# A change to a kernel

A Trainium2 kernel in raw Bass. Each change is traced through the code before it is run; then its result is given, and at the end why.

## The inputs

From the reference program:

~~~python
kernel_name = 'mk_seq_postln_d1_jaxref_r4_b7ea01'
_drawn_inputs = setup_inputs
def setup_inputs(seed: int=0):
    np.random.seed(seed)
    _w = jnp.asarray
    def _L0_attn_setup():
        import jax, jax.numpy as jnp
        import numpy as np
        key = jax.random.key(seed)
        k1, k2, k3 = jax.random.split(key, 3)
        B, S, D, N = (2, 512, 256, 16)
        H = D // N
        x = jax.random.normal(k1, (B, S, D), dtype=jnp.float32)
        W_qkv = jax.random.normal(k2, (N, D, 3 * H), dtype=jnp.float32) / np.sqrt(D).astype(np.float32)
        W_out = jax.random.normal(k3, (N, H, D), dtype=jnp.float32) / np.sqrt(D).astype(np.float32)
        return {'x': x, 'W_qkv': W_qkv, 'W_out': W_out}
    _L0_attn_in = _L0_attn_setup()
    def _L0_ffn_setup():
        import jax, jax.numpy as jnp
        import numpy as np
        B, S, D = (4, 512, 256)
        P = 9
        DM = D // 4
        EPS = 1e-05
        def _mix(x, mix_kernel):
            xp = jnp.pad(x, ((0, 0), (1, 1), (0, 0)))
            return mix_kernel[0] * xp[:, :-2] + mix_kernel[1] * xp[:, 1:-1] + mix_kernel[2] * xp[:, 2:]
        def _layernorm(h, gamma, beta):
            mu = jnp.mean(h, axis=-1, keepdims=True)
            var = jnp.var(h, axis=-1, keepdims=True)
            return (h - mu) * jax.lax.rsqrt(var + EPS) * gamma + beta
        key = jax.random.key(seed)
        ks = jax.random.split(key, 12)
        sc_in = 1.0 / np.sqrt(D)
        sc_mid = 1.0 / np.sqrt(DM)
        return {'x': jax.random.normal(ks[0], (B, S, D), dtype=jnp.float32), 'mix_kernel': jax.random.normal(ks[1], (3, D), dtype=jnp.float32) * 0.5, 'W1': jax.random.normal(ks[2], (P, D, DM), dtype=jnp.float32) * sc_in, 'b1': jnp.zeros((P, DM), dtype=jnp.float32), 'W2': jax.random.normal(ks[3], (P, DM, D), dtype=jnp.float32) * sc_mid, 'b2': jnp.zeros((P, D), dtype=jnp.float32), 'Wo1': jax.random.normal(ks[4], (D, DM), dtype=jnp.float32) * sc_in, 'bo1': jnp.zeros((DM,), dtype=jnp.float32), 'Wo2': jax.random.normal(ks[5], (DM, P), dtype=jnp.float32) * sc_mid, 'bo2': jnp.zeros((P,), dtype=jnp.float32), 'gamma': jnp.ones((D,), dtype=jnp.float32), 'beta': jnp.zeros((D,), dtype=jnp.float32)}
    _L0_ffn_in = _L0_ffn_setup()
    _d = {'L0_attn_x': _L0_attn_in['x'], 'L0_attn_W_qkv': _L0_attn_in['W_qkv'], 'L0_attn_W_out': _L0_attn_in['W_out'], 'L0_ffn_mix_kernel': _L0_ffn_in['mix_kernel'], 'L0_ffn_W1': _L0_ffn_in['W1'], 'L0_ffn_b1': _L0_ffn_in['b1'], 'L0_ffn_W2': _L0_ffn_in['W2'], 'L0_ffn_b2': _L0_ffn_in['b2'], 'L0_ffn_Wo1': _L0_ffn_in['Wo1'], 'L0_ffn_bo1': _L0_ffn_in['bo1'], 'L0_ffn_Wo2': _L0_ffn_in['Wo2'], 'L0_ffn_bo2': _L0_ffn_in['bo2'], 'L0_ffn_gamma': _L0_ffn_in['gamma'], 'L0_ffn_beta': _L0_ffn_in['beta']}
    _x0 = _d['L0_attn_x']
    _d['L0_attn_x'] = jax.random.normal(jax.random.fold_in(jax.random.key(seed), 1), (8, 1024, 256), dtype=_x0.dtype)
    del _x0
    return _d
def setup_inputs(seed=0):
    import zlib
    import numpy as np
    out = dict(_drawn_inputs(seed))
    spreads = {'L0_ffn_b1': (0.0, 0.1),
     'L0_ffn_b2': (0.0, 0.1),
     'L0_ffn_bo1': (0.0, 0.1),
     'L0_ffn_bo2': (0.0, 0.1),
     'L0_ffn_gamma': (1.0, 0.2),
     'L0_ffn_beta': (0.0, 0.1)}
    factors = {}
    for name, (base, spread) in spreads.items():
        noise = np.random.default_rng([zlib.crc32(name.encode()), seed]).standard_normal(out[name].shape)
        drawn = base * np.exp(spread * noise) if base else spread * noise
        out[name] = jnp.asarray(drawn.astype(out[name].dtype))
    for name, factor in factors.items():
        out[name] = (out[name] * factor).astype(out[name].dtype)
    return out
~~~

## The kernel

This version passes the check below. Parts that the changes do not touch are left out, as marked.

~~~python
from contextlib import ExitStack
import concourse.bass as bass
from concourse import mybir
ALU = mybir.AluOpType
ACT = mybir.ActivationFunctionType
AX_X = mybir.AxisListType.X
F32 = mybir.dt.float32
BF16 = mybir.dt.bfloat16
P = 128
BATCH, SEQ, D = 8, 1024, 256
HEADS, HD = 16, 16
KC = D // P
TILES = SEQ // P
CHUNK = 512
CHUNKS = SEQ // CHUNK
CT = CHUNK // P
QUAD = 4
QUADS = HEADS // QUAD
SLOTS = BATCH * QUADS
PARTS = 3
TERMS = [(0, 0), (0, 1), (0, 2), (1, 0), (1, 1), (2, 0)]
TROWS = len(TERMS) * HD
MROWS = TROWS + PARTS
# ... lines 24 to 29 stand in the diff
VBLOCK = (0, 2, 3, 5)
RUNS = 64
LANES = P // HD
QI = SEQ // RUNS
SENDS = QUAD + 2
PATHS, DM = 9, 64
# ... lines 36 to 38 left out
UNITS = [((h,), qt) for qt in range(CT, TILES) for h in range(QUAD)]
UNITS += [(tuple(range(h, h + 2)), qt) for qt in (3, 2) for h in range(0, QUAD, 2)]
UNITS += [(tuple(range(QUAD)), 1)]
TURN = 2
UNITS.insert(TURN, (tuple(range(QUAD)), 0))
NU = len(UNITS)
RBANKS = 2
LOADS = 16 * (2 * len(TERMS) + 1)
AHEAD = 5
STEPS_IN = 8
def identity(eng, tile, done):
    eng.memset(tile[:, :], 0.0).then_inc(done, 1)
    eng.wait_ge(done, 1)
    eng.affine_select(out=tile[:, :], in_=tile[:, :], compare_op=ALU.not_equal, fill=1.0,
                      base=0, pattern=[[-1, P]], channel_multiplier=1).then_inc(done, 1)
# ... lines 54 to 58 left out
    qs, ks, vq, loaded = quads
# ... lines 60 to 65 left out
        dst, r, part = ((qs, 0, TERMS[i][0]), (ks, HEADS * HD, TERMS[i][1]))[d % 2]
# ... lines 67 to 72 left out
class Maxima:
    def __init__(self, nc, ctx, consts, quads):
        def sem(name):
            return ctx.enter_context(nc.semaphore(name))
        self.ident, self.ident16, self.mask16 = consts
        self.qs, self.ks = quads[0], quads[1]
# ... lines 79 to 84 stand in the diff
        self.max_split = sem("a_max_split")
        self.max_sent = sem("a_max_sent")
    def banks(self, unit, i):
        heads, qt = UNITS[i]
        width = (qt + 1) * P
        if qt == 0:
            tile = unit[:, 0, :].rearrange("p (n k) -> p n k", k=P)
            return [(tile, [(tile[:, n, :], h, 0) for n, h in enumerate(heads)])]
        if qt == 1:
            tiles = [unit[:, k, :].rearrange("p (n k) -> p n k", k=width) for k in range(RBANKS)]
# ... lines 95 to 112 stand in the diff
        for mask, products in self.banks(unit, i):
            for k, (out, h, s) in enumerate(products):
                wide = out.shape[1]
                last = pe.matmul(out, self.qs[0:TROWS, j, h, q], self.ks[0:TROWS, j, h, s:s + wide],
                                 start=k == 0, stop=mask is None)
            if mask is not None:
                n = mask.shape[1] if qt < 2 else 1
# ... lines 120 to 130 stand in the diff
    def split(self, dve, ps_x, v):
        mrow, mrest, max_split = self.mrow, self.mrest, self.max_split
        dve.wait_ge(self.max_t, v + 1)
        dve.wait_ge(self.max_sent, 16 * PARTS * v)
        dve.tensor_scalar(mrow[:, 0, :], ps_x, -1.0, None, ALU.mult).then_inc(max_split, 1)
        dve.wait_ge(max_split, 4 * v + 1)
        dve.scalar_tensor_tensor(out=mrest[:, :], in0=ps_x, scalar=-1.0, in1=mrow[:, 0, :],
                                 op0=ALU.mult, op1=ALU.subtract).then_inc(max_split, 1)
        dve.wait_ge(max_split, 4 * v + 2)
        dve.tensor_copy(mrow[:, 1, :], mrest[:, :]).then_inc(max_split, 1)
        dve.wait_ge(max_split, 4 * v + 3)
        dve.tensor_tensor(mrow[:, 2, :], mrest[:, :], mrow[:, 1, :], ALU.subtract)\
           .then_inc(max_split, 1)
# ... lines 144 to 148 left out
def project_stage(nc, x, w_qkv, qk_parts, v_rows, residual, maxima, weights, stored, head, x_in,
                  consts, quads):
    with ExitStack() as ctx:
        def sb(name, shape, dt):
            return ctx.enter_context(nc.sbuf_tensor(name, shape, dt))
        def pb(name, shape, dt):
            return ctx.enter_context(nc.psum_tensor(name, shape, dt))
        def sem(name):
            return ctx.enter_context(nc.semaphore(name))
        ident, ident16, mask16 = consts
        ks, vq, loaded = quads[1:]
        wout, load_weights, weights_loaded = weights
        parts_stored, v_stored = stored
# ... lines 162 to 167 stand in the diff
        wqk = sb("p_wqk", [P, KC, QKM, P], F32)
        x_rows = x_in[:, :, :].rearrange("p (c t) d -> p c t d", c=CHUNKS)
        x_t = sb("p_x_t", [P, CHUNKS, KC, CHUNK], F32)
        cuts = [0]
        for size in (CHUNKS * QKM * PARTS * CHUNK // 2, CHUNKS * QUADS * CT * QUAD * VW):
            cuts.append(cuts[-1] + size)
# ... lines 174 to 180 left out
        ps_m = pb("p_ps_m", [P, RBANKS, CHUNK], F32)
        ps_x = ps_m[0:QUAD * TILES, 1, 0:P]
# ... lines 183 to 198 left out
        lo_done = sem("p_lo_done")
        v_kept = sem("p_v_kept")
        sum_ones = sem("p_sum_ones")
# ... lines 202 to 207 stand in the diff
        def load_x(eng, b, c):
            eng.dma_start(x_rows[:, c, :, :],
                          x[b].rearrange("(t p) d -> p t d", p=P)[:, c * CT:(c + 1) * CT, :])\
               .then_inc(x_loaded[c], 16)
        with nc.Block() as block:
            @block.sync
            def _(sp):
# ... lines 215 to 228 left out
                def turn(b, last):
                    for c in range(CHUNKS):
                        if (b, c) == (BATCH - 1, CHUNKS - 1):
                            load_piece(sp, quads, qk_parts, v_rows, 0, *PLAN[b, c])
                        store(b, c)
                        if (b, c) in PLAN and (b, c) != (BATCH - 1, CHUNKS - 1):
# ... lines 235 to 245 stand in the diff
                for c in range(CHUNKS):
                    sp.wait_ge(parts_stored[c], 16 * QKM)
# ... lines 248 to 251 left out
            def _(pool):
                identity(pool, ident, ident_done)
                pool.memset(mask16[:, :, :], 0.0).then_inc(const_done, 1)
                pool.wait_ge(const_done, 1)
                pool.affine_select(out=mask16[:, :, :], in_=mask16[:, :, :], compare_op=ALU.is_ge, fill=NEG,
                                   base=0, pattern=[[0, QUAD], [-1, P]], channel_multiplier=1).then_inc(const_done, 1)
# ... lines 258 to 263 stand in the diff
                    pool.affine_select(out=wide, in_=wide, compare_op=ALU.is_ge, fill=0.0,
                                       base=0, pattern=[[-runs, HEADS], [0, HD]], channel_multiplier=1)\
                        .then_inc(wsum_cut, 1)
                    pool.wait_ge(wsum_cut, 1)
                    pool.affine_select(out=wide, in_=wide, compare_op=ALU.is_ge, fill=0.0,
                                       base=runs - 1, pattern=[[runs, HEADS], [0, HD]], channel_multiplier=-1)\
                        .then_inc(wsum_cut, 1)
                def turn(b):
                    for c in range(CHUNKS):
                        u = b * CHUNKS + c
                        pool.wait_ge(parts_stored[c], 16 * QKM * b)
                        for m in range(QKM):
                            pool.wait_ge(mid_done, u * QKM + m + 1)
# ... lines 277 to 302 stand in the diff
                            if not isinstance(u, int) or u:
                                dve.wait_ge(lo_done, (u - 1) * QKM + m + 1)
# ... lines 305 to 310 stand in the diff
                        unit(2)
                        remain(1)
                        unit(3)
                        unit(4)
                        unit(5)
                        remain(2)
# ... lines 317 to 332 stand in the diff
                def keep_x(b, c, k):
                    act.wait_ge(xt_made, KC * (b * CHUNKS + c) + k + 1)
                    act.activation(x_t[:, c, k, :], ps_t[:, :], ACT.Copy).then_inc(xt_kept, 1)
                    if k == KC - 1 and not (isinstance(b, int) and b == BATCH - 1):
                        load_x(act, b + 1, c)
# ... lines 338 to 343 left out
                def keep_v(u, c, r):
                    act.wait_ge(v_made, 2 * u + r + 1)
                    for k in range(2):
                        kept = act.activation(
                            v_sb[:, c, :, 2 * r:2 * r + 2, (3 * k + 1) * HD:(3 * k + 3) * HD],
                            ps_v[:, :, :].rearrange("p t (j k v) -> p j t k v", j=QUADS, k=2)[:, :, :, k, :],
                            ACT.Copy)
                    kept.then_inc(v_kept, 1)
                def turn(b, last):
# ... lines 353 to 359 stand in the diff
                        if ahead_of:
                            keep_x(*ahead_of, 0)
                        if not isinstance(u, int) or u:
# ... lines 363 to 379 left out
                        else:
                            high(u, c, 3)
                            middle(u, c, 2)
                            act.wait_ge(v_stored[c], 16 * b)
# ... lines 384 to 389 stand in the diff
                for qk in range(2):
# ... lines 391 to 399 stand in the diff
                pe.wait_ge(ident_done, 2)
                def transposes(b, c, k):
                    pe.wait_ge(x_loaded[c], 16 * b + 16)
                    if not isinstance(b, int) or b or c or k:
                        pe.wait_ge(xt_kept, KC * (b * CHUNKS + c) + k)
                    for t in range(CT):
                        ins = pe.transpose(ps_t[:, t * P:(t + 1) * P],
                                           x_rows[:, c, t, k * P:(k + 1) * P], ident[:, :])
                    ins.then_inc(xt_made, 1)
                def rows(v, i):
                    if not v and not i:
                        pe.wait_ge(loaded[0], LOADS)
                        pe.wait_ge(wsum_kept, 1)
                    else:
                        pe.wait_ge(maxima.rows_max, NU * v + i)
                    if v and i == 0:
                        pe.wait_ge(loaded[1], LOADS)
                    if v and i == TURN:
                        maxima.turn(pe, ps_x, 0)
                    if v and i == TURN + 1:
                        pe.wait_ge(maxima.max_split, 2)
                    maxima.rows(pe, ps_m[:, :, :], v, i)
                def turn(b, end):
                    for c in range(CHUNKS):
# ... lines 424 to 438 left out
                        def values(r):
                            if not isinstance(u, int) or u or r:
                                pe.wait_ge(v_kept, 2 * u + r)
                            for t in range(2):
                                for k in range(KC):
                                    s = (2 * r + t) * P
                                    last = pe.matmul(ps_v[:, t, :].rearrange("p (n h) -> p n h", h=HD),
# ... lines 446 to 452 stand in the diff
                        unit(0)
                        pe.wait_ge(xt_kept, KC * (u + 1))
                        product(0)
                        unit(1)
                        product(1)
                        unit(2)
# ... lines 459 to 475 left out
                def output_sums():
                    pe.wait_ge(weights_loaded, WEIGHT_DMAS)
                    pe.wait_ge(sum_ones, 1)
                    WC = HEADS * HD // P
                    for a in range(WC):
                        last_mm = pe.matmul(ps_m[:, 0, 0:D], ones, wout[:, a, :], start=(a == 0), stop=(a == WC - 1))
                    last_mm.then_inc(wsum_made, 1)
# ... lines 483 to 491 stand in the diff
        def sb(name, shape):
            return ctx.enter_context(nc.sbuf_tensor(name, shape, F32))
        def sem(name):
            return ctx.enter_context(nc.semaphore(name))
# ... lines 496 to 501 left out
        self.wsum = sb("a_wsum", [P, HD])
        self.sums = sb("a_sums", [P, P])
        self.inv = sb("a_inv", [P, 2, P])
        self.inv_in = sb("a_inv_in", [P, HEADS, TILES, QI])
        self.in_loaded = sem("a_in_loaded")
        self.aw_sb = sb("a_aw_sb", [P, TILES, D])
# ... lines 508 to 521 left out
        heads = self.heads_out[b].rearrange("s d -> (s d)").rearrange("(n h q) -> n h q", n=HEADS, h=HD)
# ... lines 523 to 545 left out
    def load_inputs(self, sp, b):
# ... lines 547 to 550 left out
        heads = self.heads_out[b].rearrange("s d -> (s d)").rearrange("(n h l q) -> l h n q", n=HEADS, h=HD, l=LANES)
        a_in = self.a_in[:, :, :].rearrange("p t d -> p (t d)").rearrange("p (n q) -> p n q", n=HEADS)
        for r in range(LANES):
            sp.dma_start(a_in[r * HD:(r + 1) * HD, :, :], heads[r]).then_inc(self.in_loaded, 16)
    def spread_inv(self, sp, b):
# ... lines 556 to 561 left out
        for r in range(LANES):
            sp.dma_start(self.inv_in[r * HD:(r + 1) * HD, :, :, :].rearrange("h n t i -> h n (t i)"),
                         spread[r].broadcast_to((HD, HEADS, P))).then_inc(self.inv_loaded, 16)
# ... lines 565 to 584 left out
class Head:
    def __init__(self, nc, ctx):
        def sb(name, shape):
            return ctx.enter_context(nc.sbuf_tensor(name, shape, F32))
        def sem(name):
            return ctx.enter_context(nc.semaphore(name))
        sizes = [TILES * D, TILES * D, KC * (SEQ + 2), KC * SEQ, KC * SEQ]
        self.space = sb("h_space", [P, sum(sizes)])
        ends = [sum(sizes[:i + 1]) for i in range(len(sizes))]
        aw, x1, x1_t, xm, mixa = (self.space[:, b - a:b] for a, b in zip(sizes, ends))
# ... lines 595 to 597 left out
        self.xm = xm.rearrange("p (k s) -> p k s", k=KC)
# ... lines 599 to 617 left out
    def load(self, sp, residual):
        sp.wait_ge(residual.aw_stored, 16 * (BATCH - 2))
        sp.dma_start(self.aw, residual.aw_rows[0].rearrange("(t p) d -> p t d", p=P)).then_inc(self.aw_loaded[0], 16)
    def constants(self, pool):
        pool.memset(self.half[:, :], -0.5).then_inc(self.const_made, 1)
        for k in range(KC):
            pool.memset(self.x1_t[:, k, 0:SEQ + 2:SEQ + 1], 0.0).then_inc(self.const_made, 1)
# ... lines 625 to 630 left out
    def normalize(self, dve):
# ... lines 632 to 641 left out
        dve.tensor_scalar(self.ve_a[:, :], self.mv_a[:, :, 1], EPS, None, ALU.add).then_inc(self.ve_done, 1)
# ... lines 643 to 648 left out
    def transposes(self, pe, bank, g, k, ident):
        pe.wait_ge(self.x1_done, g + 1)
        for t in range(CT):
            ins = pe.transpose(bank[:, t * P:(t + 1) * P], self.x1[:, g * CT + t, k * P:(k + 1) * P], ident[:, :])
        ins.then_inc(self.xt_made, 1)
    def mix(self, dve, banks, mixk):
# ... lines 655 to 659 left out
        for k in range(KC):
# ... lines 661 to 664 left out
            dve.scalar_tensor_tensor(out=self.mixa[:, k, :], in0=self.x1_t[:, k, 1:SEQ + 1],
                                     scalar=mixk[:, 1, k:k + 1], in1=self.mixa[:, k, :],
                                     op0=ALU.mult, op1=ALU.add).then_inc(self.chain, 1)
            dve.wait_ge(self.chain, 3 + k)
            dve.scalar_tensor_tensor(out=self.xm[:, k, :], in0=self.x1_t[:, k, 2:SEQ + 2],
                                     scalar=mixk[:, 2, k:k + 1], in1=self.mixa[:, k, :],
                                     op0=ALU.mult, op1=ALU.add).then_inc(self.xm_done, 1)
def attend_stage(nc, qk_parts, v_rows, residual, maxima, head, mixk, stored, consts, quads):
    with ExitStack() as ctx:
        def sb(name, shape, dt):
            return ctx.enter_context(nc.sbuf_tensor(name, shape, dt))
        def pb(name, shape, dt):
            return ctx.enter_context(nc.psum_tensor(name, shape, dt))
        def sem(name):
            return ctx.enter_context(nc.semaphore(name))
        ident, ident16, mask16 = consts
        qs, ks, vq, loaded = quads
# ... lines 682 to 694 stand in the diff
        probs = sb("a_probs", [P, PB, QUAD, CHUNK], F32)
        ps_s = pb("a_ps_s", [P, BANKS, CHUNK], F32)
# ... lines 697 to 711 stand in the diff
            return off, CHUNK - off
        with nc.Block() as block:
            @block.sync
            def _(sp):
                def turn(b, last):
                    for j in range(QUADS):
                        t = QUADS * b + j
                        later = not (isinstance(b, int) and b == 0)
                        if later or j:
                            before, jb = (b, j - 1) if j else (b - 1, QUADS - 1)
                            if not (last and j):
                                sp.wait_ge(pv_done, NST * t)
# ... lines 724 to 727 left out
                        if later and j == 1:
# ... lines 729 to 732 left out
                            if last:
                                head.load(sp, residual)
                        if later and j == 2:
                            residual.spread_inv(sp, b - 1)
                load_quad(sp, quads, qk_parts, v_rows, 0, QUADS - 1)
                for c in range(CHUNKS):
                    sp.wait_ge(stored[0][c], 16 * BATCH * 2 * HEADS * HD // P)
# ... lines 740 to 746 stand in the diff
            def _(pool):
                def turn(b, last):
                    for j in range(QUADS):
                        t = QUADS * b + j
                        for st, (c, kt) in enumerate(STEPS):
                            if kt < c * CT:
                                continue
                            pool.wait_ge(exps[1], 2 * (NST * t + st + 1))
                            pool.sem_inc(mask_turn, 1)
                            tile = probs[:, st % PB, :, 0:P]
                            pool.affine_select(out=tile, in_=tile, compare_op=ALU.is_ge, fill=0.0, base=0,
                                               pattern=[[0, QUAD], [1, P]], channel_multiplier=-1)\
# ... lines 759 to 763 left out
                            if st == CT - 1 and j == QUADS - 3 and last:
                                for e in range(CHUNKS):
                                    pool.wait_ge(stored[0][e], 16 * BATCH * 2 * HEADS * HD // P)
                                    pool.wait_ge(stored[1][e], 16 * BATCH)
                                head.constants(pool)
                            if st == CT - 1 and j == QUADS - 2 and last:
# ... lines 770 to 776 stand in the diff
            def _(act):
                def keep_o(t, e, c, gone):
                    act.wait_ge(pv_done, NST * t + (CT if c == 0 else NST))
                    if gone is not None:
                        act.wait_ge(out_sent[e], 16 * SENDS * gone)
                    runs = CHUNK // RUNS
# ... lines 783 to 789 left out
                def turn(b):
                    for j in range(QUADS):
                        t = QUADS * b + j
                        for st, (c, kt) in enumerate(STEPS):
                            off, width = step_shape(st)
                            if st >= PB or not (isinstance(t, int) and t == 0):
                                act.wait_ge(pv_done, NST * t + st - PB + 1)
                            for h in range(QUAD):
                                n = QUAD * st + h
                                act.wait_ge(scores, QUAD * NST * t + n + 1)
                                act.activation(probs[:, st % PB, h, 0:width], ps_s[:, n % BANKS, 0:width],
                                               ACT.Exp, scale=SCALE).then_inc(exps[h % 2], 1)
                            if st == 0 and not (isinstance(t, int) and t == 0):
                                keep_o(t - 1, (j - 1) % 2, 1, sent_before(*((b, j - 1) if j else (b - 1, QUADS - 1))))
# ... lines 804 to 810 stand in the diff
            def _(dve):
                def turn(b, last):
                    for j in range(QUADS):
                        t = QUADS * b + j
# ... lines 815 to 832 stand in the diff
                head.mix(dve, [ps_m[:, i // RBANKS, i % RBANKS, :] for i in range(CHUNKS * KC)], mixk)
            @block.tensor
            def _(pe):
                def rows(v, j, i):
                    pe.wait_ge(maxima.rows_max, NU * v + i - 1)
                    if i == TURN + 2:
                        pe.wait_ge(maxima.max_split, 4 * v - 2)
                    if i == TURN:
                        maxima.turn(pe, ps_x, (j + 1) % 2)
                    maxima.rows(pe, ps_m[:, i % 2, :, :], j, i)
                def products(t, j, st):
                    c, kt = STEPS[st]
                    off, width = step_shape(st)
                    pe.wait_ge(exps[1], 2 * (NST * t + st + 1))
                    if kt >= c * CT:
                        own = sum(k >= cc * CT for cc, k in STEPS[:st + 1])
                        pe.wait_ge(masked, TILES * t + own)
                    if kt == 0:
                        pe.wait_ge(o_kept, CHUNKS * t + c)
                    for h in range(QUAD):
                        last = pe.matmul(ps_o[h * OW:(h + 1) * OW, off:CHUNK], vblocks(vq)[:, j, kt, VBLOCK[h] * HD:(VBLOCK[h] + 2) * HD],
                                         probs[:, st % PB, h, 0:width],
                                         start=(kt == 0), stop=(kt == CT * (c + 1) - 1))
                    last.then_inc(pv_done, 1)
                def turn(b, last):
                    for j in range(QUADS):
                        t = QUADS * b + j
                        more = not (last and j + 2 >= QUADS)
                        after = not (last and j == QUADS - 1)
                        before = not (isinstance(t, int) and t == 0)
                        jm = (j + 2) % QUADS
# ... lines 864 to 896 stand in the diff
def feed_stage(nc, residual, head, weights, w_loaded, out):
    with ExitStack() as ctx:
        def sb(name, shape, dt):
            return ctx.enter_context(nc.sbuf_tensor(name, shape, dt))
        def pb(name, shape, dt):
            return ctx.enter_context(nc.psum_tensor(name, shape, dt))
        def sem(name):
            return ctx.enter_context(nc.semaphore(name))
        w1_sb, w2_sb, wo2_sb, bias, mixk, row = weights
        PATHS, DM = w1_sb.shape[2] - 1, w1_sb.shape[3]
        MC = w2_sb.shape[1]
        LAST = MC - 1
# ... lines 909 to 913 left out
        ident = sb("f_ident", [P, P], F32)
# ... lines 915 to 918 left out
        xm = [head.xm, sb("f_xm", [P, KC, SEQ], F32)[:, :, :]]
# ... lines 920 to 974 left out
        stored = sem("f_stored")
# ... lines 976 to 988 left out
        with nc.Block() as block:
            @block.sync
            def _(sp):
                def store(b, c):
                    sp.wait_ge(res_done, CHUNKS * b + c + 1)
                    sp.dma_start(out[b].rearrange("(t p) d -> p t d", p=P)[:, c * CT:(c + 1) * CT, :],
                                 res[:, c, :, :]).then_inc(stored, 16)
                def turn(b, e, last):
                    if not isinstance(b, int) or b + 2 < BATCH:
                        sp.wait_ge(x1_done, CHUNKS * (b + 1))
                        load_aw(b + 2, e)
                    if not (isinstance(b, int) and b == 0):
                        for c in range(CHUNKS):
                            store(b - 1, c)
# ... lines 1003 to 1005 left out
                sp.wait_ge(residual.aw_stored, 16 * (BATCH - 2))
# ... lines 1007 to 1013 left out
                def after_second():
                    residual.store_sum(sp, BATCH - 1)
                    sp.wait_ge(residual.aw_stored, 16 * BATCH)
# ... lines 1017 to 1019 left out
                sp.wait_ge(stored, 16 * CHUNKS * BATCH)
# ... lines 1021 to 1051 left out
                def turn(b, e, last):
                    first = isinstance(b, int) and b == 0
                    for c in range(CHUNKS):
                        n = CHUNKS * b + c
                        if not first:
                            finish(norms(b, c, last))
                        if c == 0 and not last:
                            scale_a(1 if first else norms(b, c, last) + 2)
                        if c:
                            add_beta(n - 1, e, 0)
                        elif not first:
                            add_beta(n - 1, 1 - e, 1)
# ... lines 1064 to 1149 left out
            def _(dve):
# ... lines 1151 to 1252 left out
                FINISH = 2 + 2 + 2
# ... lines 1254 to 1274 left out
                def transposes(b, e, g, k):
                    pe.wait_ge(x1_done, CHUNKS * b + g + 1)
                    pe.wait_ge(xt_kept, 4 * b + 2 * g)
                    for t in range(CT):
                        ins = pe.transpose(ps_t[:, k, t * P:(t + 1) * P],
                                           x1[e][:, g * CT + t, k * P:(k + 1) * P], ident[:, :])
                    ins.then_inc(xt_made, 1)
# ... lines 1282 to 1347 left out
    HANDED.update(x=x, w_qkv=w_qkv)
# ... lines 1349 to 1352 left out
    HANDED.update(qk_parts=qk_parts, v_rows=v_rows, load_weights=load_weights)
def feed(nc, division, inputs, load_in, weights, w_loaded, out):
    w1_sb, w2_sb, wo2_sb, bias, mixk, wout_sb, row = weights
    x, w_qkv, qk_parts, v_rows, load_weights = \
        (HANDED[k] for k in ("x", "w_qkv", "qk_parts", "v_rows", "load_weights"))
    with ExitStack() as ctx:
        residual = Residual(nc, ctx, inputs, x, division.heads_out)
        head = Head(nc, ctx)
        with ExitStack() as inner:
            def sb(name, shape, dt):
                return inner.enter_context(nc.sbuf_tensor(name, shape, dt))
# ... lines 1364 to 1369 left out
            loaded = [inner.enter_context(nc.semaphore(f"s_loaded{j}")) for j in range(QUADS)]
# ... lines 1371 to 1381 left out
def layer(nc, x, w_qkv, w_out, mix_kernel, w1, b1, w2, b2, wo1, bo1, wo2, bo2, gamma, beta, out):
# ... lines 1383 to 1385 left out
    heads_out = nc.dram_tensor("heads_out", (BATCH, SEQ, D), F32).ap()
    PATHS, _, DM = w1.shape
    MC = (PATHS + 1) * DM // P
    LAST = MC - 1
    X2 = DM + PATHS
    with ExitStack() as ctx:
        def sb(name, shape, dt, stack=ctx):
            return stack.enter_context(nc.sbuf_tensor(name, shape, dt))
# ... lines 1394 to 1399 left out
        row = sb("f_row", [1, 2 * D + PATHS], F32)
# ... lines 1401 to 1431 left out
        with ExitStack() as inner:
            ident = sb("ident", [P, P], F32, inner)
# ... lines 1434 to 1438 left out
            loaded = [inner.enter_context(nc.semaphore(f"a_loaded{j}")) for j in range(QUADS)]
# ... lines 1440 to 1443 left out
def kernel(**inputs):
# ... lines 1445 to 1450 left out
    for name in _INS:
        a = _np.ascontiguousarray(inputs[name])
        arrays[f"in_{name}_dram"] = a
        args.append(nc.dram_tensor(f"in_{name}_dram", a.shape, _mybir.dt.from_np(a.dtype), kind="ExternalInput").ap())
# ... lines 1455 to 1458 left out
~~~

## The check

Each version is built for the chip and then run in the instruction-level simulator with its race detector on. The run must end, and the outputs must be finite and agree with the reference within bounds. A version can fail by a data race, a semaphore race, a deadlock, NaN or inf, wrong values, a read of memory that it has not written, or a refusal by the build. The simulator fills memory that was never written with NaN and refuses most reads of bytes that still belong to an earlier tile.

## Change 1, to the kernel above

~~~diff
--- before.py
+++ after.py
@@ -24,6 +24,7 @@
 SCALE = 0.25
 NEG = -4.0e10
 LOWEST = -3.0e38
+TWO_ONES = 1.00196075439453125
 VW = 28
 OW = 2 * HD
 VBLOCKS = QUAD * VW // HD
@@ -79,6 +80,8 @@
         self.mx = ctx.enter_context(nc.sbuf_tensor("a_mx", [P, 2, QUAD, TILES], F32))
         self.mrow = ctx.enter_context(nc.sbuf_tensor("a_mrow", [QUAD * TILES, PARTS, P], BF16))
         self.mrest = ctx.enter_context(nc.sbuf_tensor("a_mrest", [QUAD * TILES, P], F32))
+        self.causal = ctx.enter_context(nc.sbuf_tensor("a_causal", [P, SEQ], F32))
+        self.causal_made = sem("a_causal_made")
         self.rows_made = sem("a_rows_made")
         self.rows_max = sem("a_rows_max")
         self.max_t = sem("a_max_t")
@@ -95,18 +98,17 @@
             return [(tiles[k][:, :, P:width], [(tiles[k][:, n, :], heads[2 * k + n], 0) for n in range(2)])
                     for k in range(RBANKS)]
         if qt < CT:
-            return [(unit[:, k, width - P:width], [(unit[:, k, 0:width], h, 0)]) for k, h in enumerate(heads)]
-        own = width - CHUNK
+            return [(None, [(unit[:, k, 0:width], h, 0)]) for k, h in enumerate(heads)]
         return [(None, [(unit[:, 0, :], heads[0], 0)]),
-                (unit[:, 1, own - P:own], [(unit[:, 1, 0:own], heads[0], CHUNK)])]
+                (None, [(unit[:, 1, 0:width - CHUNK], heads[0], CHUNK)])]
     def span(self, unit, i):
         heads, qt = UNITS[i]
         width = (qt + 1) * P
         if qt < 2:
             return unit.rearrange("p k q -> p (k q)")[:, 0:QUAD * width].rearrange("p (n k) -> p n k", k=width)
         if qt < CT:
-            return unit[:, :, 0:width]
-        return unit.rearrange("p k q -> p (k q)")[:, 0:width]
+            return [unit[:, k, 0:width] for k in range(len(heads))]
+        return [unit.rearrange("p k q -> p (k q)")[:, 0:width]]
     def rows(self, pe, unit, j, i):
         heads, qt = UNITS[i]
         q = slice(qt * P, (qt + 1) * P)
@@ -120,11 +122,25 @@
                 copies = self.mask16[:, 0:n, :] if qt < 2 else self.mask16[:, 0, :]
                 last = pe.matmul(mask, self.ident16[:, :], copies, start=False, stop=True)
         last.then_inc(self.rows_made, 1)
-    def take(self, dve, unit, v, e, i):
+    def make_causal(self, pool):
+        causal = self.causal
+        pool.memset(causal[:, :], 0.0).then_inc(self.causal_made, 1)
+        pool.wait_ge(self.causal_made, 1)
+        pool.affine_select(out=causal[:, SEQ - P:SEQ], in_=causal[:, SEQ - P:SEQ], compare_op=ALU.is_ge,
+                           fill=NEG, base=0, pattern=[[-1, P]], channel_multiplier=1).then_inc(self.causal_made, 1)
+    def take(self, dve, unit, shown, v, e, i):
         heads, qt = UNITS[i]
         dve.wait_ge(self.rows_made, NU * v + i + 1)
-        dve.tensor_reduce(self.mx[:, e, heads[0]:heads[-1] + 1, qt], self.span(unit, i), AX_X, ALU.max)\
-           .then_inc(self.rows_max, 1)
+        if qt < 2:
+            dve.tensor_reduce(self.mx[:, e, heads[0]:heads[-1] + 1, qt], self.span(unit, i), AX_X, ALU.max)\
+               .then_inc(self.rows_max, 1)
+            return
+        width = (qt + 1) * P
+        for k, (h, row) in enumerate(zip(heads, self.span(unit, i))):
+            taken = dve.tensor_tensor_reduce(
+                out=shown[:, i % 2, k * CHUNK:k * CHUNK + width], in0=row, in1=self.causal[:, SEQ - width:SEQ],
+                scale=1.0, scalar=LOWEST, op0=ALU.add, op1=ALU.max, accum_out=self.mx[:, e, h, qt:qt + 1])
+        taken.then_inc(self.rows_max, 1)
     def turn(self, pe, ps_x, e):
         pe.transpose(ps_x, self.mx[:, e, :, :].rearrange("p n t -> p (n t)"), self.ident[:, :])\
           .then_inc(self.max_t, 1)
@@ -162,6 +178,7 @@
         space = head.space
         ones = residual.aw_sb[:, 0, 0:P]
         wide = residual.inv_in[:, :, 0, :]
+        shown = residual.inv_in[:, :, :, :].rearrange("p (e n) t i -> p e (n t i)", e=2)
         QKM = 2 * HEADS * HD // P
         HPC = P // HD
         w = sb("p_w", [P, KC, HEADS, 3 * HD], F32)
@@ -202,6 +219,7 @@
         wsum_made = sem("p_wsum_made")
         wsum_kept = sem("p_wsum_kept")
         wsum_cut = sem("p_wsum_cut")
+        wsum_done = sem("p_wsum_done")
         def pack(copy, qk, c):
             return copy(wqk[:, c, qk * QKM // 2:(qk + 1) * QKM // 2, :].rearrange("p m (n h) -> p (m n) h", h=HD),
                         w[:, c, :, qk * HD:(qk + 1) * HD])
@@ -235,11 +253,9 @@
                             load_piece(sp, quads, qk_parts, v_rows, 0, *PLAN[b, c])
                         if (b, c) == (6, 1):
                             maxima.send(sp, 0, 0)
-                load_x(sp, 0, 0)
                 for c in range(KC):
                     sp.dma_start(w[:, c, :, :], w_qkv[:, c * P:(c + 1) * P, :].rearrange("n p e -> p n e"))\
                         .then_inc(w_loaded, 16)
-                load_x(sp, 0, 1)
                 load_weights(sp)
                 turn(0, False)
                 turn(1, False)
@@ -258,6 +274,7 @@
                 pool.wait_ge(ident_done, 2)
                 pool.tensor_copy(ident16[:, :], ident[:, :]).then_inc(const_done, 1)
                 pool.memset(ones, 1.0).then_inc(sum_ones, 1)
+                maxima.make_causal(pool)
                 def cut():
                     runs = P // HEADS
                     pool.wait_ge(wsum_kept, 1)
@@ -277,26 +294,30 @@
                             pool.tensor_tensor(parts[:, c, m, 2, :], rest[:, m, :], parts[:, c, m, 1, :],
                                                ALU.subtract).then_inc(lo_done, 1)
                 turn(0)
-                with pool.Fori(1, AHEAD) as b:
+                with pool.Fori(1, AHEAD - 1) as b:
                     turn(b)
                 cut()
-                for b in range(AHEAD, BATCH):
+                for b in range(AHEAD - 1, BATCH):
                     turn(b)
             @block.vector
             def _(dve):
                 for c in range(CHUNKS):
                     dve.memset(v_sb[:, c, :, :, :].rearrange("p j t (n v) -> p (j t) n v", v=HD)
                                [:, :, 0:VBLOCKS:3, :], 1.0).then_inc(ones_done, 1)
+                key_ones = ks[TROWS:P, :, :, :].rearrange("p j n s -> p j (n s)").bitcast(F32)
+                for j in range(QUADS - 1):
+                    dve.memset(key_ones[:, j, :], TWO_ONES)
                 dve.wait_ge(w_loaded, 16 * KC)
                 for qk in range(2):
                     pack(dve.tensor_copy, qk, 0).then_inc(w_packed[0], 1)
+                dve.memset(key_ones[:, QUADS - 1, :], TWO_ONES)
                 def turn(b):
                     for c in range(CHUNKS):
                         u = b * CHUNKS + c
                         def unit(s):
                             if ahead(b, c, s):
                                 v, i = ahead(b, c, s)
-                                maxima.take(dve, ps_m[:, :, :], v, v, i)
+                                maxima.take(dve, ps_m[:, :, :], shown, v, v, i)
                                 if v and i == TURN:
                                     maxima.split(dve, ps_x, 0)
                         def remain(m):
@@ -305,6 +326,9 @@
                             dve.wait_ge(hi_done, u * QKM + m + 1)
                             dve.tensor_tensor(rest[:, m, :], ps_qk[:, m, :], parts[:, c, m, 0, :],
                                               ALU.subtract).then_inc(rest_done, 1)
+                        if isinstance(b, int) and (b, c) == (AHEAD, 0):
+                            dve.wait_ge(wsum_done, 1)
+                            dve.wait_ge(maxima.causal_made, 2)
                         unit(0)
                         unit(1)
                         remain(0)
@@ -317,16 +341,14 @@
                         unit(6)
                         unit(7)
                         remain(3)
-                        if isinstance(b, int) and b == 0:
-                            for j in range(2 * c, 2 * c + 2):
-                                dve.memset(ks[TROWS:P, j, :, :], 1.0)
-                        if isinstance(b, int) and (b, c) == (AHEAD, 0):
+                        if isinstance(b, int) and (b, c) == (AHEAD - 1, 0):
                             dve.wait_ge(wsum_cut, 2)
-                            dve.tensor_reduce(residual.wsum[:, :], wide.rearrange("p n i -> p i n"), AX_X, ALU.add)
+                            dve.tensor_reduce(residual.wsum[:, :], wide.rearrange("p n i -> p i n"), AX_X, ALU.add)\
+                               .then_inc(wsum_done, 1)
                 turn(0)
-                with dve.Fori(1, AHEAD) as b:
+                with dve.Fori(1, AHEAD - 1) as b:
                     turn(b)
-                for b in range(AHEAD, BATCH):
+                for b in range(AHEAD - 1, BATCH):
                     turn(b)
             @block.scalar
             def _(act):
@@ -353,7 +375,7 @@
                     for c in range(CHUNKS):
                         u = b * CHUNKS + c
                         ahead_of = (b, c + 1) if c + 1 < CHUNKS else None if last else (b + 1, 0)
-                        if isinstance(b, int) and (b, c) == (AHEAD, 0):
+                        if isinstance(b, int) and (b, c) == (AHEAD - 1, 0):
                             act.wait_ge(wsum_made, 1)
                             act.activation(wide, ps_m[:, 0, 0:D].rearrange("p (n i) -> p n i", i=HD), ACT.Copy)\
                                .then_inc(wsum_kept, 1)
@@ -384,6 +406,8 @@
                             keep_v(u, c, 0)
                             middle(u, c, 3)
                             keep_v(u, c, 1)
+                for c in range(CHUNKS):
+                    load_x(act, 0, c)
                 for k in range(KC):
                     keep_x(0, 0, k)
                 act.wait_ge(w_loaded, 16 * KC)
@@ -391,9 +415,9 @@
                     pack(lambda to, of: act.activation(to, of, ACT.Copy), qk, 1).then_inc(w_packed[1], 1)
                 act.wait_ge(ones_done, CHUNKS)
                 turn(0, False)
-                with act.Fori(1, AHEAD) as b:
+                with act.Fori(1, AHEAD - 1) as b:
                     turn(b, False)
-                for b in range(AHEAD, BATCH):
+                for b in range(AHEAD - 1, BATCH):
                     turn(b, b == BATCH - 1)
             @block.tensor
             def _(pe):
@@ -446,7 +470,7 @@
                                                      x_t[:, c, k, s:s + P], w[:, k, :, 2 * HD:3 * HD],
                                                      start=(k == 0), stop=(k == KC - 1))
                             last.then_inc(v_made, 1)
-                        if isinstance(b, int) and (b, c) == (AHEAD, 0):
+                        if isinstance(b, int) and (b, c) == (AHEAD - 1, 0):
                             output_sums()
                         if ahead_of:
                             transposes(*ahead_of, 0)
@@ -483,9 +507,9 @@
                 for k in range(KC):
                     transposes(0, 0, k)
                 turn(0, False)
-                with pe.Fori(1, AHEAD) as b:
+                with pe.Fori(1, AHEAD - 1) as b:
                     turn(b, False)
-                for b in range(AHEAD, BATCH):
+                for b in range(AHEAD - 1, BATCH):
                     turn(b, b == BATCH - 1)
 class Residual:
     def __init__(self, nc, ctx, inputs, x, heads_out):
@@ -682,13 +706,8 @@
         o_sb, o_kept, out_sent = residual.o_sb, residual.o_kept, residual.out_sent
         STEPS = [(c, kt) for c in range(CHUNKS) for kt in range(CT * (c + 1))]
         NST = len(STEPS)
-        COLS = [len(heads) * ((qt + 1) * P + P) for heads, qt in UNITS]
-        WIDTHS = [160 + min(CHUNK, (c + 1) * CHUNK - kt * P) for c, kt in STEPS]
-        ENDS = []
-        for st in range(NST):
-            due = sum(COLS) * sum(WIDTHS[:st + 1]) // sum(WIDTHS)
-            ENDS.append(sum(sum(COLS[:i + 1]) <= due for i in range(NU)))
-        SHARE = [range(a, b) for a, b in zip([0] + ENDS, ENDS)]
+        UNIT_AT = [0, 2.5, 4, 6, 7, 11.5, 13.5, 16, 19, 20.5, 22, 23.5, 25, 27, 29.5, 32, 33, 35, 36.5, 39.5, 43, 44.5]
+        OUT_AT = [4, 8, 12, 15, 19, 23, 29, 32, 35, 40, 44, 47]
         PB = 3
         BANKS = 3
         assert NU % 2 == 0 and QUAD * NST % BANKS == 0
@@ -697,15 +716,12 @@
         ps_m = pb("a_ps_m", [P, 2, RBANKS, CHUNK], F32)
         ps_o = pb("a_ps_o", [P, CHUNK], F32)
         ps_x = ps_m[0:QUAD * TILES, TURN % 2, 1, 0:P]
+        shown = head.xm
         scores = sem("a_scores")
         exps = [sem(f"a_exps{e}") for e in range(2)]
         mask_turn = sem("a_mask_turn")
         masked = sem("a_masked")
         pv_done = sem("a_pv_done")
-        def part(share, g):
-            n = len(share)
-            at = sorted(([2, 4, 2, 4, 1, 4] + n * [4])[:n])
-            return [i for i, a in zip(share, at) if a == g]
         def step_shape(st):
             c, kt = STEPS[st]
             off = max(kt * P - c * CHUNK, 0)
@@ -740,7 +756,7 @@
                     sp.wait_ge(stored[1][c], 16 * BATCH)
                 turn(0, False)
                 turn(1, False)
-                with sp.Fori(2, BATCH - 1) as b:
+                for b in range(2, BATCH - 1):
                     turn(b, False)
                 turn(BATCH - 1, True)
             @block.gpsimd
@@ -770,7 +786,7 @@
                                 head.scale(pool)
                 turn(0, False)
                 turn(1, False)
-                with pool.Fori(2, BATCH - 1) as b:
+                for b in range(2, BATCH - 1):
                     turn(b, False)
                 turn(BATCH - 1, True)
             @block.scalar
@@ -804,7 +820,7 @@
                             if st == CT:
                                 keep_o(t, j % 2, 0, sent_before(b, j))
                 turn(0)
-                with act.Fori(1, BATCH) as b:
+                for b in range(1, BATCH):
                     turn(b)
                 keep_o(SLOTS - 1, (QUADS - 1) % 2, 1, sent_before(BATCH - 1, QUADS - 1))
             @block.vector
@@ -815,18 +831,15 @@
                         more = not (last and j + 2 >= QUADS)
                         after = not (last and j == QUADS - 1)
                         later = not (isinstance(b, int) and b == 0)
-                        for st in range(NST):
+                        for i in range(NU):
                             if more:
-                                for i in SHARE[st]:
-                                    maxima.take(dve, ps_m[:, i % 2, :, :], t + 2, j % 2, i)
-                                    if i == TURN:
-                                        maxima.split(dve, ps_x, t + 1)
-                            elif after and st == 0:
+                                maxima.take(dve, ps_m[:, i % 2, :, :], shown, t + 2, j % 2, i)
+                            if after and i == TURN:
                                 maxima.split(dve, ps_x, t + 1)
-                            if later and j == 2 and st == 0:
+                            if later and j == 2 and i == TURN:
                                 residual.invert(dve, b - 1)
                 turn(0, False)
-                with dve.Fori(1, BATCH - 1) as b:
+                for b in range(1, BATCH - 1):
                     turn(b, False)
                 turn(BATCH - 1, True)
                 head.normalize(dve)
@@ -864,33 +877,37 @@
                         pe.wait_ge(maxima.max_sent, 16 * PARTS * (t + 1))
                         if more:
                             pe.wait_ge(loaded[jm], LOADS * (b + 1 + (j + 2) // QUADS))
-                        for st, (c, kt) in enumerate(STEPS):
+                        for n in range(QUAD * NST + 1):
+                            for i in range(NU):
+                                if more and UNIT_AT[i] == n:
+                                    rows(t + 2, jm, i)
+                            if n == 2 * QUAD and after and not more:
+                                pe.wait_ge(maxima.rows_max, NU * SLOTS)
+                                maxima.turn(pe, ps_x, (t + 1) % 2)
+                            for st in range(NST):
+                                if OUT_AT[st] == n and st:
+                                    products(t, j, st - 1)
+                                    if not after and st <= CHUNKS * KC:
+                                        head.transposes(pe, ps_m[:, (st - 1) // RBANKS, (st - 1) % RBANKS, :],
+                                                        (st - 1) // KC, (st - 1) % KC, ident)
+                                elif OUT_AT[st] == n and before:
+                                    products(t - 1, (j - 1) % QUADS, NST - 1)
+                            for i in range(NU):
+                                if more and UNIT_AT[i] == n + 0.5:
+                                    rows(t + 2, jm, i)
+                            if n == QUAD * NST:
+                                break
+                            st, h = divmod(n, QUAD)
+                            c, kt = STEPS[st]
                             off, width = step_shape(st)
                             q0 = c * CHUNK + off
-                            for h in range(QUAD):
-                                n = QUAD * st + h
-                                if before or n >= BANKS:
-                                    pe.wait_ge(exps[(n - BANKS) % 2], 2 * NST * t + (n - BANKS) // 2 + 1)
-                                pe.matmul(ps_s[:, n % BANKS, 0:width], ks[0:MROWS, j, h, kt * P:(kt + 1) * P],
-                                          qs[0:MROWS, j, h, q0:q0 + width], start=True, stop=True)\
-                                  .then_inc(scores, 1)
-                                if more:
-                                    for i in part(SHARE[st], h):
-                                        rows(t + 2, jm, i)
-                            if st == 1 and after and not more:
-                                pe.wait_ge(maxima.rows_max, NU * SLOTS)
-                                maxima.turn(pe, ps_x, (t + 1) % 2)
-                            if st >= 1:
-                                products(t, j, st - 1)
-                            elif before:
-                                products(t - 1, (j - 1) % QUADS, NST - 1)
-                            if more:
-                                for i in part(SHARE[st], QUAD):
-                                    rows(t + 2, jm, i)
-                            if not after and st < CHUNKS * KC:
-                                head.transposes(pe, ps_m[:, st // RBANKS, st % RBANKS, :], st // KC, st % KC, ident)
+                            if before or n >= BANKS:
+                                pe.wait_ge(exps[(n - BANKS) % 2], 2 * NST * t + (n - BANKS) // 2 + 1)
+                            pe.matmul(ps_s[:, n % BANKS, 0:width], ks[0:MROWS, j, h, kt * P:(kt + 1) * P],
+                                      qs[0:MROWS, j, h, q0:q0 + width], start=True, stop=True)\
+                              .then_inc(scores, 1)
                 turn(0, False)
-                with pe.Fori(1, BATCH - 1) as b:
+                for b in range(1, BATCH - 1):
                     turn(b, False)
                 turn(BATCH - 1, True)
                 products(SLOTS - 1, QUADS - 1, NST - 1)
~~~

### Trace

1. Hunks in order.
 - Constant `TWO_ONES` (fp32), later used to fill rows of `ks`.
 - `Maxima`: new `a_causal` [P, SEQ] F32 (4 KiB per partition) and semaphore `causal_made`.
 - `banks`/`span`: the PE mask is dropped for qt >= 2. `span` returns a list of rows there.
 - `make_causal`, and `take` with `tensor_tensor_reduce` (out `shown`, in0 PSUM, in1 `causal`, accumulator `mx`).
 - Project stage: `shown` is a view of `residual.inv_in`; semaphore `wsum_done`; `load_x(0, c)` moves from sync to scalar; `key_ones` memsets replace the `ks[TROWS:P]` memset of 1.0; the weight sums move from batch 5 to batch 4.
 - Attend stage: `shown = head.xm`; `UNIT_AT` and `OUT_AT` replace `SHARE`; `Fori` becomes Python `for`; the split and `invert` move to i == TURN.

2. Does `a_causal` fit? 1024 * 4 = 4096 bytes per partition. Other declarations are left out, so no total can be formed.

3. Is the new `take` in bounds? `inv_in` holds 16 * 8 * 16 = 2048 floats, so each of its two halves holds 1024. At qt = 3, k = 1 the output is 512:1024. At qt = 7 it is 0:1024. The input is `span`'s row of the same width, and `causal[:, SEQ - width:SEQ]` matches and ends in the triangular 128 columns. Only one tensor input is in PSUM, both inputs start at partition 0, and VectorE may read PSUM. `head.xm` is [P, 2, 1024], which also fits.

4. Is `causal` complete before use? Pool increments `causal_made` to 1 and 2. Vector waits for 2 at (AHEAD, 0), before `unit(0)`. `wide` shares bytes with `shown`: its reduce at (4, 0) increments `wsum_done`, and vector waits for it at (5, 0). That closes both.

5. Can `shown` be overwritten too early within a stage? Slot i % 2 is reused by unit i + 2. In attend, PE's `rows` waits `rows_max >= NU * v + i - 1`, so unit i + 2 is made only after take i is complete. The takes are on one engine, whose queue the Trainium skill's PSUM page gives as strict FIFO. This closes.

6. Are the weight sums ordered at (4, 0)? PE makes them, scalar waits `wsum_made` and increments `wsum_kept`, pool runs `cut()` before its turn(4), and vector waits `wsum_cut >= 2` at the end of (4, 0). Scalar's copy sits at the head of its chunk and does not need pool's batch 4. No cycle appears in the printed lines. The first `rows` still waits `wsum_kept`.

7. Does moving `load_x(0, c)` to scalar block? Both DMAs are issued before `keep_x(0, 0, k)`, which waits on PE's transposes, and those wait `x_loaded[c]`. Closed.

8. Attend schedule. NST = 4 + 8 = 12 and NU = 16 + 1 + 4 + 1 = 22; `UNIT_AT` has 22 entries and `OUT_AT` 12. Product st - 1 needs scores through 4 * st - 1, so `OUT_AT[st] >= 4 * st` is required. The tight entries are st = 3: 15 against 12, st = 5: 23 against 20, st = 8: 35 against 32, st = 11: 47 against 44. All hold.
 In the other direction, exp step s needs product s - 3, and score n needs exp n - 3. So `OUT_AT[s - 2] <= 4 * s + 3` is required. At s = 8 that is 29 against 35, and at s = 11 it is 40 against 47. No deadlock.

9. Turn and split. PE transposes into `ps_x` at i = TURN and vector splits after take TURN. `rows` at TURN + 2 waits `max_split >= 4 * v - 2`; with v = t + 2 that is 4 * (t + 1) + 2, which `split(t + 1)` reaches at its second instruction. When `more` is false, PE turns at n = 8 and vector splits at i == TURN. Closed.

10. Does `head.xm` hold live bytes when attend begins? Sizes are 2048, 2048, 2052, 2048, 2048 floats, so `xm` is floats 6148 to 8196 of `h_space`. The project cuts are 2 * 4 * 3 * 512 / 2 = 6144 and then 2 * 4 * 4 * 4 * 28 = 3584. The second, apparently `v_sb`, would be 6144 to 9728, though the line that assigns it is left out. Sync waits `stored[1][c]` for 16 * BATCH only inside attend, and vector has no such wait before its first take. PE's waits there are on `max_sent`, `loaded[2]` and `rows_max`, none of which the last V store feeds.
 So batch 7's V stores may be unordered with the writes to `shown`. Chunk 0's bytes are hit at once, though its store was issued a chunk earlier. Chunk 1's begin at 7936, offset 764 of the odd slot, so they are first hit at i = 9 (width 896). This is a possible race that rests partly on unprinted lines.

11. What do the `key_ones` memsets write? `ks[TROWS:P]` (partitions 96 to 127) is viewed by `bitcast(F32)`, so each fp32 word covers two bf16 elements. Two bf16 ones need the word 0x3F803F80. The fraction of that word is 0x3F80 = 16256, and 16256 / 8388608 = 0.0019378662109375.
 The constant's fraction is 0.00196075439453125 = 2^-9 + 2^-17. Times 2^23 this is 16384 + 64 = 16448 = 0x4040. The word is therefore 0x3F804040: high half 0x3F80 = 1.0, low half 0x4040 = 3.0.

12. Could `ks` be F32, which would make this harmless? Its declaration is left out. Its partner rows in `qs` receive `mrow`, declared BF16 and split in three parts, and the six `TERMS` are a bf16 product expansion. The halving bitcast and the name fit only a 16-bit `ks`.

13. Who reads those rows? The attend matmul reads `ks[0:MROWS, ...]` against `qs[0:MROWS, ...]`, where MROWS = 99 and rows 96 to 98 of `qs` hold the parts of the negated maximum. Even-numbered keys get s - 3 * max while odd keys get s - max. The loads for `ks` fill the TERMS rows 0 to 95, and no printed line rewrites rows 96 to 98. The maxima products use `0:TROWS` only, so the maxima stay right.

14. Size of the error. After `scale=0.25` an even key's weight carries an extra factor exp(-0.5 * max). Scores are sums of 16 products of roughly unit values, so a row maximum near 10 gives about exp(-5). Even keys almost vanish from numerator and denominator alike, and normalisation cannot cancel a factor that differs between keys. Only query 0, with its single key, survives. Everything stays finite: the exponents are moderate and the sums positive.

15. Weighing. The wrong constant spoils nearly every attention row on every schedule, and the values remain finite. The `head.xm` overlap with the last V stores would be met earlier in the run if the detector counts it, but it depends on unprinted assignments and waits. The counts, deadlock checks and operand rules close. The forecast is wrong values, with a data race as the second possibility.

Verdict before the run: it gives wrong values (chance of passing: 4 in 100).

### Result

The version failed with a data race.

~~~text
RaceCondition: Single-core race (core 0)
WRITE(h_space) without proper synchronization with prior op READ(h_space) that updates s_v_stored1 to 128, but this WRITE only waited on s_v_stored1 >= 112. The prior op is SDMA packets on HWDGE queue of SP (qSPDynamicHW) engines 0,1,2,3,4,5,6,7,8,9,10,11,12,13,14,15 (#146 on engine 0).
Prior Instruction I-283 :  SP DMACopy wait:S[p_v_kept]>=32 out=[dt.float32@v_rows_set+3211712:[[896, 128], [114688, 4], [1, 448]]] in=[dt.float32@h_space_set+7936:[[10244, 128], [448, 4], [1, 448]]] queue=qSPDynamicHW mode=Copy oob_is_err=True cce_op=AluOpType.bypass single_packet=False ant_dge_precooked=True  update:S[s_v_stored1]+=16
Current Instruction I-7461 : DVE TENSOR_TENSOR_REDUCE_ADD_MAX wait:S[a_rows_made]>=50 out=[dt.float32@h_space_set+7172:[[10244, 128], [1, 768]], dt.float32@a_mx_set+5:[[64, 128], [1, 1]]] in=[dt.float32@a_ps_m_set+1024:[[2048, 128], [1, 768]], dt.float32@a_causal_set+256:[[1024, 128], [1, 768]], -300000000000000000000000000000000000000, 1] isa_opcode=174 verify=True op_name=TENSOR_TENSOR_REDUCE_ADD_MAX rd1_en=True subdim=0 shape=CustomDveShape.TTSS imm2=0.0 row=1 perf_max=0 stateful=False 
~~~

## Trying a fix

Step 10 found this race: the 768 floats from h_space 7172 pass 7936, where chunk 1's V store still reads; first at i = 5, awaiting 128 on s_v_stored1. Vector must wait for both stores before its takes. Steps 11 to 13 hold too: TWO_ONES needs fraction 0.0019378662109375.

~~~diff
--- before.py
+++ after.py
@@ -25,5 +25,5 @@
 NEG = -4.0e10
 LOWEST = -3.0e38
-TWO_ONES = 1.00196075439453125
+TWO_ONES = 1.0019378662109375
 VW = 28
 OW = 2 * HD
@@ -839,4 +839,6 @@
                             if later and j == 2 and i == TURN:
                                 residual.invert(dve, b - 1)
+                for c in range(CHUNKS):
+                    dve.wait_ge(stored[1][c], 16 * BATCH)
                 turn(0, False)
                 for b in range(1, BATCH - 1):
~~~

The two waits for 16 * BATCH = 128 order every V store's read before any write to head.xm. The project stage already issued those stores, so no wait circle forms. The new constant is the word 0x3F803F80, two bf16 ones, likely the element type of ks. What remains at risk is the new attend schedule beyond its first units, together with unprinted waits; step 8's counts make a deadlock unlikely. Chance of passing: 85 in 100.

The patched version passed the check.

The patched version passed, so the two vector waits order the V stores' reads before the takes: a cure, not a quieter check. It was not run on a chip. It gives up the overlap of those stores with the first takes; `residual.inv_in`, which in the printed lines `spread_inv` first refills at b = 1, might serve as scratch in the first turn instead, with the two waits moved behind that turn; this was not run and rests partly on left-out lines. `TWO_ONES` was not tested alone, and the bf16 type of `ks` rests on a left-out line.

## Why change 1 failed

The deciding rule is in the message and in the Trainium skill's DMA page: a DMA is known complete at its full completion count, here 128 on `s_v_stored1`, and a smaller count does not order it against later work. A chip could store overwritten V values if the store were still reading; not run there.

Before the change a take wrote only `mx`, and vector's printed writes to `xm` came in `head.mix`, after every turn. The second fault has its own rule: a 4-byte fill over 2-byte elements must hold the wanted pattern in both halves.

The trace in hindsight. Step 10 reached the race. Step 15 then ranked it below the wrong values, though it said the overlap "would be met earlier in the run". The check ended at an unordered pair, before any output was compared. The missing vector wait could be seen in the printed code. The assignment of `v_sb` and the store itself were unprinted.

Step 10 also miscounted. It says chunk 1's bytes are "first hit at i = 9 (width 896)", but offset 764 lies inside width 768, the width of i = 5. It expected chunk 0 to be hit at once; the message names chunk 1, and why chunk 0 was not reported is not shown.

Step 5 leans on strict FIFO, which is not completion. The wait itself suffices: unit i + 2 in attend needs `rows_max` of NU * v + i + 1, which take i has reached. Step 8's list of tight entries leaves out st = 4 (19 against 16), which also holds.

The second fault, `TWO_ONES`, holds by the arithmetic of step 11. The patched version corrects it together with the race, so no run shows what the wrong constant alone does to the values.

To carry over. When a change turns a shared buffer into scratch for an engine, find every DMA that may still be reading those bytes and check that this engine's first write to them is ordered after that DMA's full count. A wait on another queue does not help unless the engine depends on it.
